# A change to a kernel

A Trainium2 kernel in raw Bass. Each change is traced through the code before it is run; then its result is given, and at the end why.

## The inputs

From the reference program:

~~~python
kernel_name = 'mk_seq_preln_d1_jaxref_r4_61c83c'
_drawn_inputs = setup_inputs
def setup_inputs(seed: int=0):
    np.random.seed(seed)
    _w = jnp.asarray
    def _L0_attn_setup():
        import jax, jax.numpy as jnp
        import numpy as np
        D_MODEL = 256
        N_HEADS = 16
        D_HEAD = D_MODEL // N_HEADS
        B, T = (2, 512)
        EPS = 1e-05
        key = jax.random.key(seed)
        ks = jax.random.split(key, 5)
        s = 1.0 / np.sqrt(D_MODEL)
        return {'x': jax.random.normal(ks[0], (B, T, D_MODEL), dtype=jnp.float32), 'W_q': jax.random.normal(ks[1], (D_MODEL, D_MODEL), dtype=jnp.float32) * s, 'W_k': jax.random.normal(ks[2], (D_MODEL, D_MODEL), dtype=jnp.float32) * s, 'W_v': jax.random.normal(ks[3], (D_MODEL, D_MODEL), dtype=jnp.float32) * s, 'W_o': jax.random.normal(ks[4], (D_MODEL, D_MODEL), dtype=jnp.float32) * s, 'gn_weight': jnp.ones((D_MODEL,), dtype=jnp.float32), 'gn_bias': jnp.zeros((D_MODEL,), dtype=jnp.float32)}
    _L0_attn_in = _L0_attn_setup()
    def _L0_ffn_setup():
        import jax, jax.numpy as jnp
        import numpy as np
        E = 8
        TOPK = 2
        PRIME = 11
        HASH_OFF = 7919
        N_SHARED = 1
        key = jax.random.key(seed)
        ks = jax.random.split(key, 8)
        B, T, C, Hs, Hr = (4, 2048, 256, 512, 256)
        sc = lambda k, shape, fan: jax.random.normal(k, shape, jnp.float32) * fan ** (-0.5)
        return {'x': jax.random.normal(ks[0], (B, T, C), jnp.float32), 't_emb': jax.random.normal(ks[1], (B, C), jnp.float32), 'sw1': sc(ks[2], (C, Hs), C), 'sb1': jnp.zeros((Hs,), jnp.float32), 'sw3': sc(ks[3], (C, Hs), C), 'sb3': jnp.zeros((Hs,), jnp.float32), 'sw2': sc(ks[4], (Hs, C), Hs), 'sb2': jnp.zeros((C,), jnp.float32), 'w1': sc(ks[5], (E, C, Hr), C), 'b1': jnp.zeros((E, Hr), jnp.float32), 'w2': sc(ks[6], (E, Hr, C), Hr), 'b2': jnp.zeros((E, C), jnp.float32)}
    _L0_ffn_in = _L0_ffn_setup()
    _d = {'L0_attn_x': _L0_attn_in['x'], 'L0_attn_W_q': _L0_attn_in['W_q'], 'L0_attn_W_k': _L0_attn_in['W_k'], 'L0_attn_W_v': _L0_attn_in['W_v'], 'L0_attn_W_o': _L0_attn_in['W_o'], 'L0_attn_gn_weight': _L0_attn_in['gn_weight'], 'L0_attn_gn_bias': _L0_attn_in['gn_bias'], 'L0_ffn_t_emb': _L0_ffn_in['t_emb'], 'L0_ffn_sw1': _L0_ffn_in['sw1'], 'L0_ffn_sb1': _L0_ffn_in['sb1'], 'L0_ffn_sw3': _L0_ffn_in['sw3'], 'L0_ffn_sb3': _L0_ffn_in['sb3'], 'L0_ffn_sw2': _L0_ffn_in['sw2'], 'L0_ffn_sb2': _L0_ffn_in['sb2'], 'L0_ffn_w1': _L0_ffn_in['w1'], 'L0_ffn_b1': _L0_ffn_in['b1'], 'L0_ffn_w2': _L0_ffn_in['w2'], 'L0_ffn_b2': _L0_ffn_in['b2']}
    _x0 = _d['L0_attn_x']
    _d['L0_attn_x'] = jax.random.normal(jax.random.fold_in(jax.random.key(seed), 1), (4, 1024, 256), dtype=_x0.dtype)
    del _x0
    return _d
def setup_inputs(seed=0):
    import zlib
    import numpy as np
    out = dict(_drawn_inputs(seed))
    spreads = {'L0_attn_gn_weight': (1.0, 0.2),
     'L0_attn_gn_bias': (0.0, 0.1),
     'L0_ffn_sb1': (0.0, 0.375),
     'L0_ffn_sb3': (0.0, 0.393),
     'L0_ffn_sb2': (0.0, 0.1),
     'L0_ffn_b1': (0.0, 0.503),
     'L0_ffn_b2': (0.0, 0.341)}
    factors = {}
    for name, (base, spread) in spreads.items():
        noise = np.random.default_rng([zlib.crc32(name.encode()), seed]).standard_normal(out[name].shape)
        drawn = base * np.exp(spread * noise) if base else spread * noise
        out[name] = jnp.asarray(drawn.astype(out[name].dtype))
    for name, factor in factors.items():
        out[name] = (out[name] * factor).astype(out[name].dtype)
    return out
~~~

## The kernel

This version passes the check below. Parts that the changes do not touch are left out, as marked.

~~~python
from contextlib import ExitStack
import concourse.bass as bass
from concourse import mybir
F32 = mybir.dt.float32
F32R = mybir.dt.float32r
ALU = mybir.AluOpType
ACT = mybir.ActivationFunctionType
P = 128
NBATCH, T, D = 4, 1024, 256
CB = D // P
NH, DH = 16, 16
EPS = 1e-5
SUPER = 256
NSUP = T // SUPER
TILES = SUPER // P
CH = 64
CPS = SUPER // CH
CPB = T // CH
GROUPS = NH * DH // P
PAIRS = 4
NE = 8
HS, HR = 512, 256
MS, MR = HS // P, HR // P
HALF = T // 2
ORDER = [NE - 1] + list(range(NE - 1))
MASK_COLS = dict(ident=(0, P), blockmask=(P, 2 * P), headmean=(2 * P, 3 * P), causal=(3 * P, 3 * P + CH),
                  parity=(3 * P + CH, 3 * P + CH + 2))
MASK_W = 3 * P + CH + 2
class SplitWeight:
    def __init__(self, nc, ctx, name, shape, lo_first=False):
        if not lo_first:
            self.hi = ctx.enter_context(nc.sbuf_tensor(name + "_hi", shape, F32R))
        with nc.sbuf_tensor(name + "_raw", shape, F32) as self.raw:
            pass
        self.lo = ctx.enter_context(nc.sbuf_tensor(name + "_lo", shape, F32R))
        if lo_first:
            self.hi = ctx.enter_context(nc.sbuf_tensor(name + "_hi", shape, F32R))
    def flat(self, part, first=0, end=None):
        a = part[:, first:end]
        return a.rearrange("p a b -> p (a b)") if len(a.shape) == 3 else a.rearrange("p a b c -> p (a b c)")
def ahead(b, s, k):
    return b + (s + k) // NSUP, (s + k) % NSUP
def moe_retention(nc, xa, xs, wattn, gnw, gnb, sw1, sw3, sw2, w1, w2, sb1, sb3, b1, sb2, b2, decay, masks, out):
    x1_dram = nc.dram_tensor("x1_scratch", [NBATCH, P, NE * D], F32).ap()
    last = NBATCH - 1
    with ExitStack() as ctx:
        def sem(name):
            return ctx.enter_context(nc.semaphore(name))
        banks = [ctx.enter_context(nc.psum_tensor(f"bank{i}", [P, 512], F32)) for i in range(8)]
        p_bank, s_bank, y_bank = banks[0:2], banks[2], banks[3:5]
        a_bank, b_bank, c_bank = banks[5:8]
        last_out_bank = (c_bank, y_bank[0], y_bank[1], s_bank)
        h1_bank, h3_bank = (a_bank, p_bank[0]), (b_bank, p_bank[1])
        e_bank, o_bank = (*y_bank, a_bank, b_bank), (s_bank, c_bank)
        def sb(name, shape, dt=F32, stack=ctx):
            return stack.enter_context(nc.sbuf_tensor(name, shape, dt))
        sw1_split = SplitWeight(nc, ctx, "sw1", [P, CB, HS])
# ... lines 58 to 85 left out
            def sb1_(name, shape, dt=F32):
                return sb(name, shape, dt, phase1)
# ... lines 88 to 117 left out
        x2hi = sb("x2hi", [P, CB, T + P], F32R)
        x2lo = sb("x2lo", [P, CB, T + P], F32R)
# ... lines 120 to 124 left out
        glo = [sb("glo0", [P, MS, HALF], F32R), glo1]
        def const(name):
            return msk[:, slice(*MASK_COLS[name])]
        def by_chunks(a):
            return a[:].rearrange("p g (c j) -> p c g j", c=CPS)
        def t_bank(h):
            return p_bank[0] if isinstance(h, int) and h == 1 else a_bank
        def t2_bank(b, j):
            if isinstance(b, int) and b == 0:
                return (a_bank, b_bank, c_bank, c_bank)[j]
            return (a_bank, b_bank, p_bank[0], p_bank[1])[j]
        def expert_buffer(e):
            return 3 if e == NE - 1 else e % 3
        ident, blockmask, headmean, causal, parity = (const(n) for n in ("ident", "blockmask", "headmean", "causal", "parity"))
# ... lines 139 to 149 left out
        sw13_landed, sw13_hi, sw13_lo = sem("sw13_landed"), sem("sw13_hi"), sem("sw13_lo")
# ... lines 151 to 160 left out
        c2_landed, bias_landed, xl_landed, xr_landed, stored = (
            sem(n) for n in ("c2_landed", "bias_landed", "xl_landed", "xr_landed", "stored"))
# ... lines 163 to 167 left out
        t2_done, x2hi_ready, x2lo_ready = sem("t2_done"), sem("x2hi_ready"), sem("x2lo_ready")
# ... lines 169 to 192 left out
            def reload(b, s):
                sp.wait_ge(t_done, b * NSUP + (s + 1))
                sp.dma_start(xin[s][:], xa[b * NSUP + (NSUP + s)]).then_inc(x_landed[s], 16)
            def store_x1(b):
                sp.wait_ge(x1_ready, (b + 1) * 4)
                sp.dma_start(x1_dram[b], xres[:]).then_inc(x1_stored, 16)
            def next_xres(b):
                sp.wait_ge(x1_stored, b * 16)
                sp.dma_start(xres[:], xs[b]).then_inc(xres_landed, 16)
            def store(b):
                for half in range(2):
                    sp.wait_ge(o_ready, b * NE + 4 * (half + 1))
                    at = slice(4 * half, 4 * half + 4)
                    sp.dma_start(out[b].rearrange("p (s d) -> p s d", s=NE)[:, at, :], xr[:, at, :]).then_inc(stored, 16)
                sp.wait_ge(stored, (b + 1) * 32)
# ... lines 208 to 235 left out
        def _(pe):
# ... lines 237 to 331 left out
            def head_means(b):
                pe.wait_ge(kT_ready, (b + 1) * NSUP if isinstance(b, int) and b == last else b * NSUP + (NSUP + 2))
                pe.wait_ge(gn_aggr, b + 1)
                nc.tensor.matmul(c_bank[:, 0:GROUPS], headmean, y_mv[:, :, 0], start=True, stop=True).then_inc(gn_mean, 1)
            def head_vars(b):
                pe.wait_ge(gn_e, b + 1)
                nc.tensor.matmul(c_bank[:, 8:8 + GROUPS], headmean, y_e[:], start=True, stop=True).then_inc(gn_var, 1)
            def output(b, j, bank):
                if j == 0:
                    pe.wait_ge(ylo_ready, (b + 1) * GROUPS)
                elif not (isinstance(b, int) and b == last):
                    pe.wait_ge(x1_ready, b * 4 + j)
                for i in range(2):
                    at = (2 * j + i) * P
                    w = [(yhi[:, c, at:at + P], ylo[:, c, at:at + P]) for c in range(CB)]
                    mm = split_product(bank[:, i * D:(i + 1) * D], w, [(wo_hi[:, c, :], wo_lo[:, c, :]) for c in range(CB)])
                mm.then_inc(o_done, 1)
            def step(b, s, norm=False, out=False):
                static = isinstance(b, int)
                g = b * NSUP + s
                more = [not (static and g + k >= NBATCH * NSUP) for k in range(3)]
                if more[1]:
                    project(*ahead(b, s, 1))
                for c in range(CPS):
                    if c == 0:
                        scores(b, s, 0)
                    if c + 1 < CPS:
                        scores(b, s, c + 1)
                    elif more[1]:
                        k_by_tokens(*ahead(b, s, 1))
                    if out and c >= 2:
                        output(b - 1, c, c_bank)
                    retain(b, s, c)
                    if c == 1 and more[2]:
                        transpose_x(*ahead(b, s, 2))
                    if norm and c == 0:
                        head_means(b - 1)
                    if norm and c == 1:
                        head_vars(b - 1)
                    if out and c < 2:
                        output(b - 1, c, c_bank)
                    if not more[1]:
                        if c == 0:
                            for j in range(3):
                                transpose_x2(0, j)
                        if c == 2:
                            transpose_x2(0, 3)
                            pe.wait_ge(c2_landed, 48)
                            pe.wait_ge(sw13_lo, 2)
                            shared(0, 0)
                if out:
                    pe.wait_ge(x1_ready, b * 4)
            def transpose_x2(b, j):
                half, c = j // CB, j % CB
                if isinstance(b, int) and b == 0:
                    if j == 3:
                        pe.wait_ge(x2lo_ready, 3)
                elif j == 0:
                    pe.wait_ge(gelu_ready, b * NE)
                if c == 0:
                    pe.wait_ge(xn2_ready, b * 2 + (half + 1))
                for t in range(4):
                    mm = nc.tensor.transpose(t2_bank(b, j)[:, t * P:(t + 1) * P],
                                             xl[:, 4 * half + t, c * P:(c + 1) * P], ident)
                mm.then_inc(t2_done, 1)
            def shared(b, i):
                half, m = i // MS, i % MS
                if i == 0:
                    pe.wait_ge(x2lo_ready, b * 4 + 2)
                elif i == 1:
                    pe.wait_ge(x2lo_ready, b * 4 + 4)
                x = [(x2hi[:, c, half * HALF:(half + 1) * HALF], x2lo[:, c, half * HALF:(half + 1) * HALF]) for c in range(CB)]
                for w13, bank, done, read in ((sw1_split, h1_bank, h1_done, sil_ready), (sw3_split, h3_bank, h3_done, gf_ready)):
                    if i >= 2:
                        pe.wait_ge(read, b * 8 + (i - 1))
                    w = [(w13.hi[:, c, m * P:(m + 1) * P], w13.lo[:, c, m * P:(m + 1) * P]) for c in range(CB)]
                    split_product(bank[m % 2][:], w, x).then_inc(done, 1)
            def expert(b, q):
# ... lines 410 to 416 left out
                for m in range(MR):
                    w = [(w1_split.hi[:, e, c, m * P:(m + 1) * P], w1_split.lo[:, e, c, m * P:(m + 1) * P]) for c in range(CB)]
                    mm = split_product(e_bank[q % 4][:, m * 2 * P:(m + 1) * 2 * P], w, x)
                mm.then_inc(e_done, 1)
            def slot(b, s):
                if s in (0, 4):
# ... lines 423 to 437 left out
            def experts(b, more):
                for q in range(3):
                    expert(b, q)
                for q in range(3, NE):
                    expert(b, q)
                    slot(b, q - 3)
                slot(b, NE - 3)
                if more:
                    for j in range(4):
                        transpose_x2(b + 1, j)
                slot(b, NE - 2)
                slot(b, NE - 1)
# ... lines 450 to 460 left out
                step(b + 1, 1, out=True)
            step(NBATCH - 1, 2)
            step(NBATCH - 1, 3)
            pe.wait_ge(x2lo_ready, 4)
            head_means(last)
            shared(0, 1)
            head_vars(last)
            for i in range(2, MS + 1):
                shared(0, i)
            for j in range(4):
                output(last, j, last_out_bank[j])
# ... lines 472 to 482 left out
        def _(act):
            def high_x(b, s):
                h = b * NSUP + s
                act.wait_ge(t_done, h + 1)
                nc.scalar.activation(xhi[:].rearrange("p c t -> p (c t)"), t_bank(h)[:], ACT.Copy).then_inc(xhi_ready, 1)
            def copy_v(b, s):
                h = b * NSUP + s
                act.wait_ge(v_done, h + 1)
                nc.scalar.activation(vtok[s % 2][:].rearrange("p t g n -> p (t g n)"), a_bank[:], ACT.Copy)
                src = a_bank[:].rearrange("p (t r h e) -> p t r h e", t=TILES, h=2, e=DH)
                dst = vexp[s % 2][:].rearrange("p (t f) r (h e) -> p t f r h e", f=2, h=2)
                for f in range(2):
                    for h2 in range(2):
                        last = nc.scalar.activation(dst[64 * h2:64 * h2 + 64, :, f, :, h2, :],
                                                    src[64 * f:64 * f + 64, :, :, h2, :], ACT.Copy)
                last.then_inc(v_copied, 1)
            def copy_k(b, s):
                h = b * NSUP + s
                act.wait_ge(kt_done, h + 1)
                nc.scalar.activation(ktok[s % 2][:].rearrange("p t g n -> p (t g n)"), b_bank[:], ACT.Copy).then_inc(ktok_copied, 1)
            def spread_q(b, s):
                h = b * NSUP + s
                act.wait_ge(qT_ready, h + 1)
                for p in range(PAIRS):
                    at = slice(32 * p, 32 * p + 32)
                    cp = nc.scalar.activation(qexp_hi[s % 2][at, :, :, p, :], qT[s % 2][at].rearrange("p g (c i) -> p c g i", c=CPS),
                                              ACT.Copy)
                cp.then_inc(qexp_hi_ready, 1)
            def copy_y(b, s, c):
                n = (b * NSUP + s) * CPS + c
                act.wait_ge(y_done, n + 1)
                if s == 0 and c == 0 and not (isinstance(b, int) and b == 0):
                    act.wait_ge(y0_moved, b)
                dst = y0[:, :, c * CH:(c + 1) * CH] if s == 0 else yT[:, :, (s * CPS + c) * CH:(s * CPS + c + 1) * CH]
                nc.scalar.activation(dst,
                                     y_bank[c % 2][:, 0:GROUPS * CH].rearrange("p (g i) -> p g i", g=GROUPS),
                                     ACT.Copy).then_inc(y_copied, 1)
            def normalise_y(b):
                act.wait_ge(gn_ready, b + 1)
                act.wait_ge(y0_moved, b + 1)
                for g in range(GROUPS):
                    nc.scalar.activation(yn[:, g, :].rearrange("p (s k u) -> p s k u", s=NE, k=CPB),
                                         yT[:, g, :].rearrange("p (k s u) -> p s k u", s=NE, k=CPB),
                                         ACT.Identity, bias=y_b[:, g:g + 1], scale=y_a[:, g:g + 1]).then_inc(yn_ready, 1)
            def high_y(b, g):
                act.wait_ge(yn_ready, b * GROUPS + (g + 1))
                nc.scalar.activation(yhi[:, g, :], yn[:, g, :], ACT.Copy).then_inc(yhi_ready, 1)
            def step(b, s, norm=False, out=False):
                static = isinstance(b, int)
                g = b * NSUP + s
                more = [not (static and g + k >= NBATCH * NSUP) for k in range(3)]
                if more[1]:
                    spread_q(*ahead(b, s, 1))
                    copy_v(*ahead(b, s, 1))
                copy_y(b, s, 0)
                if not more[1]:
                    high_x2(0, 0)
                copy_y(b, s, 1)
                if more[2]:
                    high_x(*ahead(b, s, 2))
                if not more[1]:
                    high_x2(0, 1)
                    high_x2(0, 2)
                copy_y(b, s, 2)
                if more[1]:
                    copy_k(*ahead(b, s, 1))
                else:
                    high_x2(0, 3)
                    silu(0, 0)
                copy_y(b, s, 3)
                if norm:
                    normalise_y(b - 1)
                    for g in range(GROUPS):
                        high_y(b - 1, g)
                if not more[1]:
                    high_w1(0)
                    high_w1(1)
            def high_w1(part):
                if part == 0:
                    act.wait_ge(w1_landed, 16)
                es = slice(part * NE // 2, (part + 1) * NE // 2)
                nc.scalar.activation(w1_split.hi[:, es], w1_split.raw[:, es], ACT.Copy).then_inc(w1_hi, 1)
            def high_w2(part):
                if part == 0:
                    act.wait_ge(w2_landed, 16)
                es = slice(part * NE // 2, (part + 1) * NE // 2)
                nc.scalar.activation(w2_split.hi[:, es], w2_split.raw[:, es], ACT.Copy, scale=0.25).then_inc(w2_hi, 1)
            def high_x2(b, j):
                half, c = j // CB, j % CB
                act.wait_ge(t2_done, b * 4 + (j + 1))
                cp = nc.scalar.activation(x2hi[:, c, half * HALF:(half + 1) * HALF], t2_bank(b, j)[:], ACT.Copy)
                if half == 0:
                    cp = nc.scalar.activation(x2hi[:, c, T:T + P], t2_bank(b, j)[:, 0:P], ACT.Copy)
                cp.then_inc(x2hi_ready, 1)
            def silu(b, i):
                m = i % MS
                act.wait_ge(h1_done, b * 8 + (i + 1))
                if i >= 2:
                    act.wait_ge(gf_ready, b * 8 + (i - 1))
                nc.scalar.activation(sil[i % 2][:], h1_bank[i % 2][:], ACT.Silu, bias=s1b[:, m:m + 1]).then_inc(sil_ready, 1)
            def high_gate(b, i):
                act.wait_ge(gf_ready, b * 8 + (i + 1))
                nc.scalar.activation(ghi[i // MS][:, i % MS, :], gf[i % 3][:], ACT.Copy).then_inc(ghi_ready, 1)
            def experts(b, more):
                for q in range(NE):
                    e = ORDER[q]
                    act.wait_ge(e_done, b * NE + (q + 1))
                    if q >= 2:
                        act.wait_ge(elo_ready, b * NE + (q - 1))
                    if q >= 4:
                        act.wait_ge(slot_done, b * NE + (q - 2))
                    for m in range(MR):
                        ge = nc.scalar.activation(hf[q % 2][:, m, :], e_bank[q % 4][:, m * 2 * P:(m + 1) * 2 * P], ACT.Gelu,
                                                  bias=r1b[:, e, m:m + 1])
                    ge.then_inc(gelu_ready, 1)
                    act.wait_ge(gelu_ready, b * NE + (q + 1))
                    nc.scalar.activation(ehi[expert_buffer(e)][:], hf[q % 2][:], ACT.Copy).then_inc(ehi_ready, 1)
                    if q == 1:
                        high_gate(b, 2 * MS - 1)
                if more:
                    for j in range(4):
                        high_x2(b + 1, j)
            for i in range(3):
                act.dma_start(wqkv_split.raw[:, i], wattn[:, i]).then_inc(w_landed[i], 16)
            for i in range(3):
                act.wait_ge(w_landed[i], 16)
                nc.scalar.activation(wqkv_split.hi[:, i], wqkv_split.raw[:, i], ACT.Copy).then_inc(whi_ready, 1)
                if i == 1:
                    high_x(0, 0)
# ... lines 612 to 617 left out
            act.wait_ge(w_landed[3], 16)
            nc.scalar.activation(wo_hi, wo_split.raw[:, 0], ACT.Copy).then_inc(whi_ready, 1)
            step(0, 0)
            act.wait_ge(sw13_landed, 32)
            for w in (sw1_split, sw3_split):
                nc.scalar.activation(w.hi[:], w.raw[:], ACT.Copy).then_inc(sw13_hi, 1)
            step(0, 1)
            with act.Fori(0, NBATCH - 1) as b:
# ... lines 626 to 628 left out
                step(b + 1, 1, out=True)
            step(NBATCH - 1, 2)
            step(NBATCH - 1, 3)
            silu(0, 1)
            normalise_y(last)
            silu(0, 2)
            high_gate(0, 0)
            high_y(last, 0)
            silu(0, 3)
            high_y(last, 1)
            high_gate(0, 1)
            silu(0, 4)
            high_gate(0, 2)
            high_gate(0, 3)
            act.wait_ge(sw2_landed, 16)
            nc.scalar.activation(sw2_split.hi[:], sw2_split.raw[:], ACT.Copy, scale=0.5).then_inc(sw2_hi, 1)
            high_w2(0)
            high_w2(1)
# ... lines 647 to 658 left out
        def _(dve):
            def passed(s, value):
                dve.wait_ge(s, value)
                dve.sem_inc(dve_passed, 1)
            def ln_sums(b, s):
                h = b * NSUP + s
                dve.wait_ge(x_landed[s], (b + 1) * 16)
                for t in range(TILES):
                    st = nc.vector.bn_stats(ln_st[:, t, :], xin[s][:, t, :])
                st.then_inc(ln_stats, 1)
                passed(ln_stats, h + 1)
                for t in range(TILES):
                    ag = nc.vector.bn_aggr(ln_mv[:, t, :], ln_st[:, t, :])
                ag.then_inc(ln_aggr, 1)
                dve.wait_ge(ln_aggr, h + 1)
                nc.vector.tensor_scalar(ln_ve[:], ln_mv[:, :, 1], EPS, None, ALU.add).then_inc(ln_var, 1)
            def ln_apply(b, s):
                h = b * NSUP + s
                dve.wait_ge(ln_rstd, h + 1)
                for t in range(TILES):
                    ts = nc.vector.tensor_scalar(xin[s][:, t, :], xin[s][:, t, :], ln_mv[:, t, 0:1], ln_r[:, t:t + 1],
                                                 ALU.subtract, ALU.mult)
                ts.then_inc(xn_ready, 1)
            def spread_k_hi(b, s):
                h = b * NSUP + s
                dve.wait_ge(kT_ready, h + 1)
                for odd in range(2):
                    ts = nc.vector.tensor_scalar(keo_hi[s % 2][:, :, :, odd, :], by_chunks(kT[s % 2]), parity[:, odd:odd + 1], None, ALU.mult)
                ts.then_inc(keo_hi_ready, 1)
            def spread_k_lo(b, s, odd):
                dve.wait_ge(keo_hi_ready, b * NSUP + (s + 1))
                for g in range(GROUPS):
                    tt = nc.vector.scalar_tensor_tensor(keo_lo[s % 2][:, :, g, odd, :], by_chunks(kT[s % 2])[:, :, g, :],
                                                        parity[:, odd:odd + 1], keo_hi[s % 2][:, :, g, odd, :].bitcast(F32),
                                                        ALU.mult, ALU.subtract)
                if odd:
                    tt.then_inc(keo_ready, 1)
            def low_x(b, s):
                h = b * NSUP + s
                dve.wait_ge(xhi_ready, h + 1)
                nc.vector.tensor_tensor(xlo[:].rearrange("p c t -> p (c t)"), t_bank(h)[:],
                                        xhi[:].rearrange("p c t -> p (c t)").bitcast(F32), ALU.subtract).then_inc(xlo_ready, 1)
            def decay_qk(b, s, i):
                h = b * NSUP + s
                dst, bank, done, ready = ((qT, b_bank, q_done, qT_ready), (kT, c_bank, k_done, kT_ready))[i]
                dve.wait_ge(done, h + 1)
                nc.vector.tensor_tensor(dst[s % 2][:], bank[:].rearrange("p (g t) -> p g t", g=GROUPS),
                                        dec[:, i, :, s * SUPER:(s + 1) * SUPER], ALU.mult).then_inc(ready, 1)
            def mask_scores(b, s, c):
                n = (b * NSUP + s) * CPS + c
                dve.wait_ge(sc_done, n + 1)
                nc.vector.tensor_tensor(pm[c % 2][:], p_bank[c % 2][:].rearrange("p (a i) -> p a i", i=CH),
                                        causal.unsqueeze(1).broadcast_to([P, 2 * PAIRS, CH]), ALU.mult).then_inc(pm_ready, 1)
            def mask_state(b, s, c):
                m = s * CPS + c
                if m == CPB - 1:
                    return
                dve.wait_ge(s_done, b * (CPB - 1) + (m + 1))
                nc.vector.tensor_tensor(state[c % 2][:], s_bank[:, 0:GROUPS * P].rearrange("p (g e) -> p g e", g=GROUPS),
                                        blockmask.unsqueeze(1).broadcast_to([P, GROUPS, P]), ALU.mult).then_inc(s_ready, 1)
            def y_sums(b, s):
                dve.wait_ge(y_copied, (b * NSUP + (s + 1)) * CPS)
                for g in range(GROUPS):
                    st = nc.vector.bn_stats(y_st[:, g, s, :], y0[:, g, :] if s == 0 else yT[:, g, s * SUPER:(s + 1) * SUPER])
                st.then_inc(y_stats, 1)
            def gn_channels(b):
                passed(y_stats, (b + 1) * NSUP)
                for g in range(GROUPS):
                    ag = nc.vector.bn_aggr(y_mv[:, g, :], y_st[:, g, :, :].rearrange("p s k -> p (s k)"))
                ag.then_inc(gn_aggr, 1)
            def gn_spread(b):
                dve.wait_ge(gn_mean, b + 1)
                nc.vector.tensor_copy(y_mh[:], c_bank[:, 0:GROUPS])
                nc.vector.tensor_tensor(y_d[:], c_bank[:, 0:GROUPS], y_mv[:, :, 0], ALU.subtract).then_inc(gn_dev, 1)
                dve.wait_ge(gn_dev, b + 1)
                nc.vector.tensor_tensor(y_dd[:], y_d[:], y_d[:], ALU.mult).then_inc(gn_sq, 1)
                dve.wait_ge(gn_sq, b + 1)
                nc.vector.tensor_tensor(y_e[:], y_dd[:], y_mv[:, :, 1], ALU.add).then_inc(gn_e, 1)
            def gn_eps(b):
                dve.wait_ge(gn_var, b + 1)
                nc.vector.tensor_scalar(y_ve[:], c_bank[:, 8:8 + GROUPS], EPS, None, ALU.add).then_inc(gn_ve, 1)
            def gn_affine(b):
                dve.wait_ge(gn_rstd, b + 1)
                nc.vector.tensor_tensor(y_a[:], y_r[:], gn_w[:], ALU.mult).then_inc(gn_a, 1)
                dve.wait_ge(gn_a, b + 1)
                nc.vector.tensor_tensor(y_ma[:], y_mh[:], y_a[:], ALU.mult).then_inc(gn_ma, 1)
                dve.wait_ge(gn_ma, b + 1)
                nc.vector.tensor_tensor(y_b[:], gn_b[:], y_ma[:], ALU.subtract).then_inc(gn_ready, 1)
            def low_y(b, g):
                dve.wait_ge(yhi_ready, b * GROUPS + (g + 1))
                nc.vector.tensor_tensor(ylo[:, g, :], yn[:, g, :], yhi[:, g, :].bitcast(F32), ALU.subtract).then_inc(ylo_ready, 1)
            def residual(b, j, bank):
                if j == 0:
                    dve.wait_ge(xres_landed, (b + 1) * 16)
                dve.wait_ge(o_done, b * 4 + (j + 1))
                part = xres[:, 2 * j:2 * j + 2, :].rearrange("p s d -> p (s d)")
                nc.vector.tensor_tensor(part, bank[:], part, ALU.add).then_inc(x1_ready, 1)
            def step(b, s, norm=False, out=False):
                static = isinstance(b, int)
# ... lines 758 to 763 left out
                    gn_channels(b - 1)
                if more[2]:
                    ln_sums(*ahead(b, s, 2))
                if more[1]:
                    decay_qk(*ahead(b, s, 1), 0)
                    decay_qk(*ahead(b, s, 1), 1)
                if more[2]:
                    ln_apply(*ahead(b, s, 2))
                if early:
                    ln2_sums(0, 0)
                if not more[1]:
                    ln2_apply(0, 1)
                mask_scores(b, s, 0)
                mask_scores(b, s, 1)
                if more[1]:
                    spread_k_hi(*ahead(b, s, 1))
                mask_state(b, s, 0)
                if out:
                    residual(b - 1, 0, c_bank)
                mask_scores(b, s, 2)
                if norm:
                    gn_spread(b - 1)
                if early:
                    ln2_apply(0, 0)
                if not more[1]:
                    low_x2(0, 0)
                mask_state(b, s, 1)
                if out:
                    residual(b - 1, 1, c_bank)
# ... lines 793 to 797 left out
                if more[2]:
                    low_x(*ahead(b, s, 2))
                if not more[1]:
                    low_x2(0, 1)
                    low_x2(0, 2)
                mask_state(b, s, 2)
                if more[1]:
                    spread_k_lo(*ahead(b, s, 1), 0)
                if norm:
                    gn_affine(b - 1)
                if out:
                    residual(b - 1, 3, c_bank)
                if not more[1]:
                    low_x2(0, 3)
                mask_state(b, s, 3)
                if more[1]:
                    spread_k_lo(*ahead(b, s, 1), 1)
                if early:
                    ln2_sums(0, 1)
                if not more[1]:
                    gate(0, 0)
            def ln2_sums(b, half):
                if half == 0:
                    dve.wait_ge(xl_landed, (b + 1) * 16)
                for t in range(4):
                    bs = nc.vector.bn_stats(ln2_st[:, t, :], xl[:, 4 * half + t, :])
                bs.then_inc(ln2_stats, 1)
                passed(ln2_stats, b * 2 + (half + 1))
                for t in range(4):
                    ag = nc.vector.bn_aggr(ln2_mv[:, t, :], ln2_st[:, t, :])
                ag.then_inc(ln2_aggr, 1)
                dve.wait_ge(ln2_aggr, b * 2 + (half + 1))
                nc.vector.tensor_scalar(ln2_ve[:], ln2_mv[:, :, 1], EPS, None, ALU.add).then_inc(ln2_var, 1)
            def ln2_apply(b, half):
                dve.wait_ge(ln2_rstd, b * 2 + (half + 1))
                for t in range(4):
                    ts = nc.vector.tensor_scalar(xl[:, 4 * half + t, :], xl[:, 4 * half + t, :], ln2_mv[:, t, 0:1], ln2_r[:, t:t + 1],
                                                 ALU.subtract, ALU.mult)
                ts.then_inc(xn2_ready, 1)
            def low_x2(b, j):
                half, c = j // CB, j % CB
                dve.wait_ge(x2hi_ready, b * 4 + (j + 1))
                at = slice(half * HALF, (half + 1) * HALF)
                tt = nc.vector.tensor_tensor(x2lo[:, c, at], t2_bank(b, j)[:], x2hi[:, c, at].bitcast(F32), ALU.subtract)
                if half == 0:
                    tt = nc.vector.tensor_tensor(x2lo[:, c, T:T + P], t2_bank(b, j)[:, 0:P], x2hi[:, c, T:T + P].bitcast(F32),
                                                 ALU.subtract)
                tt.then_inc(x2lo_ready, 1)
            def gate(b, i):
                m = i % MS
                if i >= 3:
                    dve.wait_ge(glo_ready, b * 8 + (i - 2))
                dve.wait_ge(h3_done, b * 8 + (i + 1))
                dve.wait_ge(sil_ready, b * 8 + (i + 1))
                nc.vector.scalar_tensor_tensor(gf[i % 3][:], h3_bank[i % 2][:], s3b[:, m:m + 1], sil[i % 2][:],
                                               ALU.add, ALU.mult).then_inc(gf_ready, 1)
            def low_gate(b, i):
                half, m = i // MS, i % MS
                dve.wait_ge(ghi_ready, b * 8 + (i + 1))
                nc.vector.tensor_tensor(glo[half][:, m, :], gf[i % 3][:], ghi[half][:, m, :].bitcast(F32),
                                        ALU.subtract).then_inc(glo_ready, 1)
            def low_expert(b, q):
                k = expert_buffer(ORDER[q])
                dve.wait_ge(ehi_ready, b * NE + (q + 1))
                nc.vector.tensor_tensor(elo[k][:], hf[q % 2][:], ehi[k][:].bitcast(F32), ALU.subtract).then_inc(elo_ready, 1)
            def add_slot(b, s):
                if s == 0:
                    dve.wait_ge(biased, b + 1)
                dve.wait_ge(slot_done, b * NE + (s + 1))
                nc.vector.tensor_tensor(xr[:, s, :], o_bank[s % 2][:, 0:D], xr[:, s, :], ALU.add).then_inc(o_ready, 1)
            def experts(b, more):
                low_expert(b, 0)
                low_expert(b, 1)
                low_gate(b, 2 * MS - 1)
                for q in range(2, NE):
                    if more and q in (2, 4):
                        ln2_sums(b + 1, q // 2 - 1)
                    low_expert(b, q)
                    if more and q in (2, 4):
                        ln2_apply(b + 1, q // 2 - 1)
                    add_slot(b, q - 2)
                if more:
                    for j in range(4):
                        low_x2(b + 1, j)
                add_slot(b, NE - 2)
                add_slot(b, NE - 1)
            def low_w2(w, hi_done, scale, first, end):
                dve.wait_ge(*hi_done)
                nc.vector.scalar_tensor_tensor(w.flat(w.lo, first, end), w.flat(w.raw, first, end), scale,
                                               w.flat(w.hi, first, end).bitcast(F32), ALU.mult, ALU.subtract).then_inc(w2_lo, 1)
# ... lines 888 to 892 left out
            def low_w(i):
                w, j = (wqkv_split, i) if i < 3 else (wo_split, 0)
                lo, raw, hi = w.lo[:, j], w.raw[:, j], w.hi[:, j]
                dve.wait_ge(whi_ready, i + 1)
                nc.vector.tensor_tensor(lo, raw, hi.bitcast(F32), ALU.subtract).then_inc(wlo_ready, 1)
            low_w(0)
            ln_apply(0, 1)
# ... lines 900 to 922 left out
            y_sums(last, NSUP - 1)
            gn_channels(last)
            gn_spread(last)
            gate(0, 1)
            gn_eps(last)
            gn_affine(last)
            low_gate(0, 0)
            low_y(last, 0)
            gate(0, 2)
            low_y(last, 1)
            low_gate(0, 1)
            gate(0, 3)
            low_gate(0, 2)
# ... lines 936 to 955 left out
        def _(pool):
            def passed(s, value):
                pool.wait_ge(s, value)
                pool.sem_inc(pool_passed, 1)
            def ln_power(b, s):
                pool.wait_ge(ln_var, b * NSUP + (s + 1))
                nc.gpsimd.tensor_tensor(ln_r[:], ln_ve[:], minus_half[:, 0:TILES], ALU.pow).then_inc(ln_rstd, 1)
            def gn_power(b):
                pool.wait_ge(gn_ve, b + 1)
                nc.gpsimd.tensor_tensor(y_r[:], y_ve[:], minus_half[:, 0:GROUPS], ALU.pow).then_inc(gn_rstd, 1)
            def move_y0(b):
                if not (isinstance(b, int) and b == 0):
                    passed(yn_ready, b * GROUPS)
                passed(y_copied, b * CPB + CPS)
                nc.gpsimd.tensor_copy(yT[:, :, 0:SUPER], y0[:]).then_inc(y0_moved, 1)
            def low_y(b, g):
                passed(yhi_ready, b * GROUPS + (g + 1))
                nc.gpsimd.tensor_tensor(ylo[:, g, :], yn[:, g, :], yhi[:, g, :].bitcast(F32), ALU.subtract).then_inc(ylo_ready, 1)
            def spread_q_low(b, s):
                h = b * NSUP + s
                passed(qexp_hi_ready, h + 1)
                for p in range(PAIRS):
                    if p:
                        pool.wait_ge(qexp_lo_ready, h * PAIRS + p)
                    at = slice(32 * p, 32 * p + 32)
                    nc.gpsimd.tensor_tensor(qexp_lo[s % 2][at, :, :, p, :], by_chunks(qT[s % 2])[at],
                                            qexp_hi[s % 2][at, :, :, p, :].bitcast(F32), ALU.subtract).then_inc(qexp_lo_ready, 1)
                passed(qexp_lo_ready, (h + 1) * PAIRS)
            def step(b, s, norm=False, out=False):
                static = isinstance(b, int)
                g = b * NSUP + s
                if out:
                    low_y(b - 1, 0)
                if not (static and g + 2 >= NBATCH * NSUP):
                    ln_power(*ahead(b, s, 2))
                if out:
                    low_y(b - 1, 1)
                if not (static and g + 1 >= NBATCH * NSUP):
                    spread_q_low(*ahead(b, s, 1))
                if norm:
                    gn_power(b - 1)
                if s == 1:
                    move_y0(b)
            def ln2_power(b, half):
                pool.wait_ge(ln2_var, b * 2 + (half + 1))
                nc.gpsimd.tensor_tensor(ln2_r[:], ln2_ve[:], minus_half[:], ALU.pow).then_inc(ln2_rstd, 1)
            def experts(b, more):
                pool.wait_ge(xr_landed, (b + 1) * 16)
                nc.gpsimd.tensor_tensor(xr[:], xr[:], slot_bias[:], ALU.add).then_inc(biased, 1)
                if more:
                    ln2_power(b + 1, 0)
                    ln2_power(b + 1, 1)
            def low_w(w, hi_ready, count, first, end, done):
                passed(hi_ready, count)
                nc.gpsimd.tensor_tensor(w.flat(w.lo, first, end), w.flat(w.raw, first, end),
                                        w.flat(w.hi, first, end).bitcast(F32), ALU.subtract).then_inc(done, 1)
            def slot_bias_sums():
                pool.wait_ge(bias_landed, 32)
                nc.gpsimd.tensor_scalar(sbias[:], sbias[:], 0.5, None, ALU.mult)
                nc.gpsimd.tensor_copy(bias7[:], slot_bias[:, NE - 1, :]).then_inc(bias_part, 1)
                for i, s in enumerate(reversed(range(NE))):
                    pool.wait_ge(bias_part, i + 1)
                    before = slot_bias[:, s - 1, :] if s else bias7[:]
                    nc.gpsimd.tensor_tensor(slot_bias[:, s, :], slot_bias[:, s, :], before, ALU.add).then_inc(bias_part, 1)
            def slot_bias_means():
                passed(bias_part, NE + 1)
                nc.gpsimd.tensor_scalar(slot_bias[:], slot_bias[:], 0.25, None, ALU.mult).then_inc(bias_part, 1)
                pool.wait_ge(bias_part, NE + 2)
                nc.gpsimd.tensor_tensor(slot_bias[:], slot_bias[:], sbias[:].unsqueeze(1).broadcast_to([P, NE, D]),
                                        ALU.add).then_inc(bias_ready, 1)
            nc.gpsimd.memset(minus_half[:], -0.5).then_inc(half_set, 1)
            pool.wait_ge(half_set, 1)
            def clear_q(i):
                for q in (qexp_hi[i], qexp_lo[i]):
                    nc.gpsimd.memset(q[:].bitcast(F32), 0.0).then_inc(cleared, 1)
# ... lines 1031 to 1043 left out
                step(b + 1, 1, out=True)
            step(NBATCH - 1, 2)
            step(NBATCH - 1, 3)
            ln2_power(0, 0)
            ln2_power(0, 1)
            slot_bias_sums()
            for part in range(4):
                if part == 2:
                    gn_power(last)
                low_w(w1_split, w1_hi, part // 2 + 1, part * NE // 4, (part + 1) * NE // 4, w1_lo)
            slot_bias_means()
            pool.wait_ge(bias_ready, 1)
            with pool.Fori(0, last) as b:
                experts(b, True)
            experts(last, False)
def constants():
# ... lines 1060 to 1071 left out
    masks[:, slice(*MASK_COLS["causal"])] = np.tile(time[None, :] >= time[:, None], (2, 1))
    masks[:, slice(*MASK_COLS["parity"])] = (np.arange(P)[:, None] // DH % 2) == np.arange(2)[None, :]
    return decay, masks, residue
def kernel(**inputs):
# ... lines 1076 to 1080 left out
    def by_partition(w):
        return w.reshape(-1, P, w.shape[-1]).transpose(1, 0, 2)
# ... lines 1083 to 1106 left out
    args = {k: nc.dram_tensor(k, v.shape, mybir.dt.from_np(v.dtype), kind="ExternalInput").ap() for k, v in arrays.items()}
    out = nc.dram_tensor("out", [NBATCH, P, NE * D], F32, kind="ExternalOutput").ap()
# ... lines 1109 to 1113 left out
~~~

## The check

Each version is built for the chip and then run in the instruction-level simulator with its race detector on. The run must end, and the outputs must be finite and agree with the reference within bounds. A version can fail by a data race, a semaphore race, a deadlock, NaN or inf, wrong values, a read of memory that it has not written, or a refusal by the build. The simulator fills memory that was never written with NaN and refuses most reads of bytes that still belong to an earlier tile.

## Change 1, to the kernel above

~~~diff
--- before.py
+++ after.py
@@ -51,6 +51,7 @@
         a_bank, b_bank, c_bank = banks[5:8]
         last_out_bank = (c_bank, y_bank[0], y_bank[1], s_bank)
         h1_bank, h3_bank = (a_bank, p_bank[0]), (b_bank, p_bank[1])
+        t2_bank = (a_bank, b_bank, p_bank[0], p_bank[1])
         e_bank, o_bank = (*y_bank, a_bank, b_bank), (s_bank, c_bank)
         def sb(name, shape, dt=F32, stack=ctx):
             return stack.enter_context(nc.sbuf_tensor(name, shape, dt))
@@ -129,10 +130,6 @@
             return a[:].rearrange("p g (c j) -> p c g j", c=CPS)
         def t_bank(h):
             return p_bank[0] if isinstance(h, int) and h == 1 else a_bank
-        def t2_bank(b, j):
-            if isinstance(b, int) and b == 0:
-                return (a_bank, b_bank, c_bank, c_bank)[j]
-            return (a_bank, b_bank, p_bank[0], p_bank[1])[j]
         def expert_buffer(e):
             return 3 if e == NE - 1 else e % 3
         ident, blockmask, headmean, causal, parity = (const(n) for n in ("ident", "blockmask", "headmean", "causal", "parity"))
@@ -370,28 +367,19 @@
                         head_vars(b - 1)
                     if out and c < 2:
                         output(b - 1, c, c_bank)
-                    if not more[1]:
-                        if c == 0:
-                            for j in range(3):
-                                transpose_x2(0, j)
-                        if c == 2:
-                            transpose_x2(0, 3)
-                            pe.wait_ge(c2_landed, 48)
-                            pe.wait_ge(sw13_lo, 2)
-                            shared(0, 0)
+                    if c == 0 and not more[1]:
+                        transpose_x2(0, 0)
+                        transpose_x2(0, 1)
                 if out:
                     pe.wait_ge(x1_ready, b * 4)
             def transpose_x2(b, j):
                 half, c = j // CB, j % CB
-                if isinstance(b, int) and b == 0:
-                    if j == 3:
-                        pe.wait_ge(x2lo_ready, 3)
-                elif j == 0:
+                if j == 0 and not (isinstance(b, int) and b == 0):
                     pe.wait_ge(gelu_ready, b * NE)
                 if c == 0:
                     pe.wait_ge(xn2_ready, b * 2 + (half + 1))
                 for t in range(4):
-                    mm = nc.tensor.transpose(t2_bank(b, j)[:, t * P:(t + 1) * P],
+                    mm = nc.tensor.transpose(t2_bank[j][:, t * P:(t + 1) * P],
                                              xl[:, 4 * half + t, c * P:(c + 1) * P], ident)
                 mm.then_inc(t2_done, 1)
             def shared(b, i):
@@ -461,11 +449,14 @@
                 step(b + 1, 1, out=True)
             step(NBATCH - 1, 2)
             step(NBATCH - 1, 3)
-            pe.wait_ge(x2lo_ready, 4)
+            transpose_x2(0, 2)
+            transpose_x2(0, 3)
             head_means(last)
-            shared(0, 1)
+            pe.wait_ge(c2_landed, 48)
+            pe.wait_ge(sw13_lo, 2)
+            shared(0, 0)
             head_vars(last)
-            for i in range(2, MS + 1):
+            for i in range(1, MS + 1):
                 shared(0, i)
             for j in range(4):
                 output(last, j, last_out_bank[j])
@@ -535,28 +526,20 @@
                     spread_q(*ahead(b, s, 1))
                     copy_v(*ahead(b, s, 1))
                 copy_y(b, s, 0)
-                if not more[1]:
-                    high_x2(0, 0)
                 copy_y(b, s, 1)
                 if more[2]:
                     high_x(*ahead(b, s, 2))
                 if not more[1]:
+                    high_x2(0, 0)
                     high_x2(0, 1)
-                    high_x2(0, 2)
                 copy_y(b, s, 2)
                 if more[1]:
                     copy_k(*ahead(b, s, 1))
-                else:
-                    high_x2(0, 3)
-                    silu(0, 0)
                 copy_y(b, s, 3)
                 if norm:
                     normalise_y(b - 1)
                     for g in range(GROUPS):
                         high_y(b - 1, g)
-                if not more[1]:
-                    high_w1(0)
-                    high_w1(1)
             def high_w1(part):
                 if part == 0:
                     act.wait_ge(w1_landed, 16)
@@ -570,9 +553,9 @@
             def high_x2(b, j):
                 half, c = j // CB, j % CB
                 act.wait_ge(t2_done, b * 4 + (j + 1))
-                cp = nc.scalar.activation(x2hi[:, c, half * HALF:(half + 1) * HALF], t2_bank(b, j)[:], ACT.Copy)
+                cp = nc.scalar.activation(x2hi[:, c, half * HALF:(half + 1) * HALF], t2_bank[j][:], ACT.Copy)
                 if half == 0:
-                    cp = nc.scalar.activation(x2hi[:, c, T:T + P], t2_bank(b, j)[:, 0:P], ACT.Copy)
+                    cp = nc.scalar.activation(x2hi[:, c, T:T + P], t2_bank[j][:, 0:P], ACT.Copy)
                 cp.then_inc(x2hi_ready, 1)
             def silu(b, i):
                 m = i % MS
@@ -629,16 +612,21 @@
                 step(b + 1, 1, out=True)
             step(NBATCH - 1, 2)
             step(NBATCH - 1, 3)
+            high_x2(0, 2)
+            high_x2(0, 3)
+            silu(0, 0)
+            high_w1(0)
+            normalise_y(last)
             silu(0, 1)
-            normalise_y(last)
+            high_y(last, 0)
             silu(0, 2)
             high_gate(0, 0)
-            high_y(last, 0)
-            silu(0, 3)
             high_y(last, 1)
             high_gate(0, 1)
+            silu(0, 3)
+            high_gate(0, 2)
             silu(0, 4)
-            high_gate(0, 2)
+            high_w1(1)
             high_gate(0, 3)
             act.wait_ge(sw2_landed, 16)
             nc.scalar.activation(sw2_split.hi[:], sw2_split.raw[:], ACT.Copy, scale=0.5).then_inc(sw2_hi, 1)
@@ -764,15 +752,15 @@
                     gn_channels(b - 1)
                 if more[2]:
                     ln_sums(*ahead(b, s, 2))
+                if early:
+                    ln2_sums(0, 0)
                 if more[1]:
                     decay_qk(*ahead(b, s, 1), 0)
                     decay_qk(*ahead(b, s, 1), 1)
                 if more[2]:
                     ln_apply(*ahead(b, s, 2))
                 if early:
-                    ln2_sums(0, 0)
-                if not more[1]:
-                    ln2_apply(0, 1)
+                    ln2_apply(0, 0)
                 mask_scores(b, s, 0)
                 mask_scores(b, s, 1)
                 if more[1]:
@@ -783,10 +771,6 @@
                 mask_scores(b, s, 2)
                 if norm:
                     gn_spread(b - 1)
-                if early:
-                    ln2_apply(0, 0)
-                if not more[1]:
-                    low_x2(0, 0)
                 mask_state(b, s, 1)
                 if out:
                     residual(b - 1, 1, c_bank)
@@ -798,8 +782,7 @@
                 if more[2]:
                     low_x(*ahead(b, s, 2))
                 if not more[1]:
-                    low_x2(0, 1)
-                    low_x2(0, 2)
+                    ln2_apply(0, 1)
                 mask_state(b, s, 2)
                 if more[1]:
                     spread_k_lo(*ahead(b, s, 1), 0)
@@ -808,14 +791,13 @@
                 if out:
                     residual(b - 1, 3, c_bank)
                 if not more[1]:
-                    low_x2(0, 3)
+                    low_x2(0, 0)
+                    low_x2(0, 1)
                 mask_state(b, s, 3)
                 if more[1]:
                     spread_k_lo(*ahead(b, s, 1), 1)
                 if early:
                     ln2_sums(0, 1)
-                if not more[1]:
-                    gate(0, 0)
             def ln2_sums(b, half):
                 if half == 0:
                     dve.wait_ge(xl_landed, (b + 1) * 16)
@@ -838,9 +820,9 @@
                 half, c = j // CB, j % CB
                 dve.wait_ge(x2hi_ready, b * 4 + (j + 1))
                 at = slice(half * HALF, (half + 1) * HALF)
-                tt = nc.vector.tensor_tensor(x2lo[:, c, at], t2_bank(b, j)[:], x2hi[:, c, at].bitcast(F32), ALU.subtract)
+                tt = nc.vector.tensor_tensor(x2lo[:, c, at], t2_bank[j][:], x2hi[:, c, at].bitcast(F32), ALU.subtract)
                 if half == 0:
-                    tt = nc.vector.tensor_tensor(x2lo[:, c, T:T + P], t2_bank(b, j)[:, 0:P], x2hi[:, c, T:T + P].bitcast(F32),
+                    tt = nc.vector.tensor_tensor(x2lo[:, c, T:T + P], t2_bank[j][:, 0:P], x2hi[:, c, T:T + P].bitcast(F32),
                                                  ALU.subtract)
                 tt.then_inc(x2lo_ready, 1)
             def gate(b, i):
@@ -923,10 +905,12 @@
             y_sums(last, NSUP - 1)
             gn_channels(last)
             gn_spread(last)
+            low_x2(0, 2)
+            low_x2(0, 3)
+            gn_eps(last)
+            gate(0, 0)
+            gn_affine(last)
             gate(0, 1)
-            gn_eps(last)
-            gn_affine(last)
-            low_gate(0, 0)
             low_y(last, 0)
             gate(0, 2)
             low_y(last, 1)
@@ -990,6 +974,8 @@
                     ln_power(*ahead(b, s, 2))
                 if out:
                     low_y(b - 1, 1)
+                if static and g + 2 == NBATCH * NSUP:
+                    ln2_power(0, 0)
                 if not (static and g + 1 >= NBATCH * NSUP):
                     spread_q_low(*ahead(b, s, 1))
                 if norm:
@@ -1009,7 +995,7 @@
                 passed(hi_ready, count)
                 nc.gpsimd.tensor_tensor(w.flat(w.lo, first, end), w.flat(w.raw, first, end),
                                         w.flat(w.hi, first, end).bitcast(F32), ALU.subtract).then_inc(done, 1)
-            def slot_bias_sums():
+            def slot_biases():
                 pool.wait_ge(bias_landed, 32)
                 nc.gpsimd.tensor_scalar(sbias[:], sbias[:], 0.5, None, ALU.mult)
                 nc.gpsimd.tensor_copy(bias7[:], slot_bias[:, NE - 1, :]).then_inc(bias_part, 1)
@@ -1017,7 +1003,6 @@
                     pool.wait_ge(bias_part, i + 1)
                     before = slot_bias[:, s - 1, :] if s else bias7[:]
                     nc.gpsimd.tensor_tensor(slot_bias[:, s, :], slot_bias[:, s, :], before, ALU.add).then_inc(bias_part, 1)
-            def slot_bias_means():
                 passed(bias_part, NE + 1)
                 nc.gpsimd.tensor_scalar(slot_bias[:], slot_bias[:], 0.25, None, ALU.mult).then_inc(bias_part, 1)
                 pool.wait_ge(bias_part, NE + 2)
@@ -1044,14 +1029,11 @@
                 step(b + 1, 1, out=True)
             step(NBATCH - 1, 2)
             step(NBATCH - 1, 3)
-            ln2_power(0, 0)
             ln2_power(0, 1)
-            slot_bias_sums()
+            slot_biases()
+            gn_power(last)
             for part in range(4):
-                if part == 2:
-                    gn_power(last)
                 low_w(w1_split, w1_hi, part // 2 + 1, part * NE // 4, (part + 1) * NE // 4, w1_lo)
-            slot_bias_means()
             pool.wait_ge(bias_ready, 1)
             with pool.Fori(0, last) as b:
                 experts(b, True)
~~~

### Trace

1. The hunks in order.
   - `t2_bank` becomes a tuple `(a_bank, b_bank, p_bank[0], p_bank[1])`; the function form, with `c_bank` for batch 0, goes.
   - PE `step`: at (3,3), c=0, only `transpose_x2(0, 0)` and `(0, 1)` remain. `(0, 2)`, `(0, 3)` and `shared(0, 0)` leave.
   - `transpose_x2`: the `x2lo_ready >= 3` wait goes. `gelu_ready` is still skipped for static b=0.
   - PE tail: transposes 2 and 3, `head_means`, waits on `c2_landed` and `sw13_lo`, `shared(0, 0)`, `head_vars`, shared 1..4.
   - ACT `step` and tail: `high_x2`, `silu`, `high_w1`, `high_y` and `high_gate` are reordered.
   - DVE `step`: `ln2_sums(0, 0)`, `ln2_apply` and `low_x2` move; `gate(0, 0)` leaves.
   - DVE tail: adds `low_x2(0, 2)`, `(0, 3)`, `gate(0, 0)`; removes the line `low_gate(0, 0)`.
   - Pool: `ln2_power(0, 0)` moves into `step` at g=14; the slot bias functions merge; `gn_power(last)` precedes all `low_w`.

2. Can Pool and DVE block each other in step(3,2)? Pool at g=14 runs `ln2_power(0, 0)`, waiting `ln2_var >= 1`. DVE raises that in `ln2_sums(0, 0)`, now before `decay_qk(3,3,..)`, then waits `ln2_rstd >= 1`. Pool needs `qexp_hi_ready` only afterwards. `ln2_sums(0, 1)` ends DVE step(3,2) and gives `ln2_var` 2. Pool step(3,3) is empty, then `ln2_power(0, 1)` gives `ln2_rstd` 2 for `ln2_apply(0, 1)`. Overwriting `ln2_ve` follows the `ln2_rstd >= 1` wait. Who starts the `xl` load is left out; the printed part has no cycle.

3. Transposes 0 and 1 keep their place after `retain(3,3,0)` and their banks a and b. `xn2_ready >= 1` comes from step(3,2). ACT `high_x2(0, 0)` waits `t2_done >= 1`, and DVE `low_x2(0, 0)` waits `x2hi_ready >= 1`. `shared(0, 0)` overwrites `a_bank` and `b_bank` after `x2lo_ready >= 2`, by which time both readers of each have finished.

4. Are `p_bank[0]` and `p_bank[1]` free for transposes 2 and 3? Their last users are scores 2 and 3 of step(3,3), read by `mask_scores`. `transpose_x2(0, 2)` waits `xn2_ready >= 2`, raised by `ln2_apply(0, 1)`, which DVE issues after `mask_scores(b, s, 2)`. The call for c=3 and the body of `retain` are left out, though `retain(3,3,3)` consumes the `pm` that the last `mask_scores` produces. The next writer, `shared(0, 1)`, waits `x2lo_ready >= 4`, after `low_x2(0, 2)` and `(0, 3)`.

5. `c_bank` for `head_means(last)`: its former transpose readers are gone, so the removed `x2lo_ready >= 4` wait is not needed there. The remaining reader is `decay_qk(3,3,1)`, covered by `kT_ready >= 16`. `head_vars` uses columns 8 and 9 with its own start flag; the Trainium skill's PSUM page says that flag clears bits, not data, so the means survive.

6. The tail, walked across engines. PE: transposes 2 and 3, `head_means` (needs `gn_aggr` 4), `shared(0, 0)`. DVE: `gn_spread` (needs `gn_mean` 4), `low_x2(0, 2)`, `(0, 3)`, `gn_eps` (needs `gn_var` 4 from `head_vars`, after `shared(0, 0)`), `gate(0, 0)` (needs `h3_done` 1, `sil_ready` 1). ACT: `high_x2(0, 2)`, `(0, 3)`, `silu(0, 0)`, `high_w1(0)`, `normalise_y(last)`. Pool: `slot_biases`, `gn_power(last)` on `gn_ve` 4, so `gn_rstd` 4 and `gn_affine` follow. Then `silu(0, 1)`, `gate(0, 1)`, `high_y(last, 0)`, `low_y(last, 0)`, `silu(0, 2)`, `gate(0, 2)`. Each wait has a producer earlier in its own queue. `high_w1(1)` needs only `silu(0, 4)` behind `gf_ready` 3, and Pool parts 2 and 3 wait for it.

7. `low_gate` calls for batch 0. Old tail: `low_gate(0, 0)`, later `low_gate(0, 1)`, `low_gate(0, 2)`, then left-out lines, and `low_gate(b, 2 * MS - 1)` in `experts`. The removed `low_gate(0, 0)` has no `+` line anywhere. Is it in the left-out DVE lines 936 to 955? The hunk headers settle this: after the DVE tail hunk (-923,10 +905,12) the offset is -16, and the next hunk is -990 +974, also -16, so nothing between them changed. The old code already made that call once, and a second one there would give nine increments for `gate`'s counts of `b * 8`. So it is gone.

8. Consequence for data: `glo[0][:, 0, :]` is never written for batch 0, though the shared product's correction term reads `glo`. Whether those bytes are virgin or hold data of the closed phase-1 region depends on left-out allocations; `glo0` is allocated after that region is released, like `x2hi`. Stale finite bytes are therefore plausible.

9. Consequence for counts. `low_gate` is the only printed increment of `glo_ready`. `gate(0, 3)` waits `glo_ready >= 1`: `low_gate(0, 1)` now supplies 1, so it passes. `gate(0, 4)` waits 2: `low_gate(0, 2)` supplies the second. If the left-out gates keep this spacing, `gate(0, i)` sees exactly i-2, with no slack. A tighter spacing would already stop DVE on its own increment. By the end of batch 0, after `low_gate(0, 7)` in `experts(0)`, the total is 7 instead of 8.

10. Who needs 8? PE `slot` has a special case `if s in (0, 4):`, the first slot of each half, whose waits are left out. Slot 4 reads the second half's `glo[1]`, including the m=3 block written by `low_gate(0, 7)`. The numbering `b * 8 + k` used by `gate` makes that block's completion count 8. A correct passing kernel has to order this read after that write, and `glo_ready >= b * 8 + 8` is the matching wait. With 7 reached, PE stops at `slot(0, 4)`. DVE in `experts(0)` reaches `add_slot(0, 4)`, whose `dve.wait_ge(slot_done, b * NE + (s + 1))` asks for 5. The eighth increment could come only from `low_gate(1, 0)`, which DVE issues after `experts(0)`. PE waits for DVE and DVE for PE.

11. Could `slot(0, 0)` fail before that? It would wait for about 4 increments, which now arrive with `low_gate(0, 4)`, later than before, so no reader gets ahead of a writer through this count. It does read the unwritten block. Virgin bytes would fail the check there, and reused bytes would pass silently.

12. Weighing. The moved bank uses, normalisation and Pool order hold on the printed waits. The dropped `low_gate(0, 0)` leaves `glo_ready` one short for ever and one block of `glo[0]` unwritten. The shortage stops PE and DVE during batch 0's slots on every schedule, so no output is finished. A failed read at `slot(0, 0)` is the main alternative. The forecast is a hang.

Verdict before the run: it deadlocks (chance of passing: 4 in 100).

### Result

The version read memory that it had not written, or went out of bounds.

~~~text
RuntimeError: Attempt to read data for sbuf tensor glo0 (id: 111) accessed memory that's potentially conflicting with
  - pm1 (line 57, 
~~~

## Trying a fix

Step 7 found the dropped `low_gate(0, 0)`; step 8 found its unwritten block of `glo[0]`, which is the message's `glo0` (id 111). The named `pm1` likely held those bytes earlier; the text is cut after "line 57,". The repair restores that write before `gate(0, 3)` reuses `gf[0]`.

~~~diff
--- before.py
+++ after.py
@@ -915,4 +915,5 @@
             gate(0, 2)
             low_y(last, 1)
+            low_gate(0, 0)
             low_gate(0, 1)
             gate(0, 3)
~~~

`low_gate(0, 0)` waits `ghi_ready >= 1`, which ACT raises before `high_y(last, 1)`, already needed by the preceding `low_y(last, 1)`, so no cycle arises. It fills the missing block and restores the eighth `glo_ready` increment of batch 0. `gate(0, 3)` then follows the readers of `gf[0]`. The remaining risk is a second fault in left-out waits; the printed orders look consistent, so a pass is likely. Chance of passing: 86 in 100.

The patched version passed the check.

The run confirms that restoring `low_gate(0, 0)` closes the fault; it was not run on a chip. The patch cures it: the block is written, and the rest of change 1 stays. The call brings only its own wait on `ghi_ready`, which the kernel before the change also had, and the reordering is kept. The call could also stand directly after `gate(0, 2)`, since `high_gate(0, 0)` precedes `high_y(last, 1)` on ACT. The eighth `glo_ready` increment rests partly on left-out calls, and the run does not isolate it.

## Why change 1 failed

The rule comes from the check as described: it "refuses most reads of bytes that still belong to an earlier tile". Before the change, the call in the DVE tail wrote the block first. The reader is likely the first PE `slot` of half 0, whose lines are left out.

By the code, a chip would be harmed (not run): the low part of that gate block would be whatever its bytes last held, likely attention-phase data as the message's `pm1` suggests, since the allocations are left out. Nothing printed would report it. Whether the chip would also hang on the missing `glo_ready` increment depends on lines not printed.

The trace in hindsight. Steps 7 and 8 had the fault. The error is in step 11: "reused bytes would pass silently". That ignored the stated check, under which both cases of step 8 fail at the first read.

Step 11 also places that read in `slot(0, 0)`, ahead of the supposed stop at `slot(0, 4)`. Step 12 should therefore have put the read first.

Step 10 stated as certain a wait for `glo_ready` 8 in `slot`, whose lines are not printed; no run shows that hang. Step 12's stop "on every schedule" rests on the same unprinted wait. The count of 7 at the end of batch 0 is sound if the left-out lines make the remaining calls once each, and the patched version then restores it to 8.

Step 6's "Each wait has a producer earlier in its own queue" is badly put: most producers are on other engines.

To carry over. When a reordering drops one call of a writer, list the block only that call fills and its first reader, and ask whether the program reaches that read before any count shortage stops it. If it does, most such reads fail this check, whether the block reuses freed space or its bytes were never written.
